# A change to a kernel

A Trainium2 kernel in raw Bass. Each change is traced through the code before it is run; then its result is given, and at the end why.

## The inputs

From the reference program:

~~~python
kernel_name = 'mk_metaformer_d2_conv_nchw512_r4_7f288f'
~~~

The reference program's inputs, by name, type and shape:

~~~text
x: float32 [8, 128, 16, 16]
L0_conv_w_qkv: float32 [384, 128, 1, 1]
L0_conv_w_dw: float32 [384, 1, 5, 5]
L0_conv_w_pw: float32 [384, 8, 1, 1]
L0_conv_w_proj: float32 [128, 256, 1, 1]
L0_conv_bn_gamma: float32 [128]
L0_conv_bn_beta: float32 [128]
L0_conv_bn_mean: float32 [128]
L0_conv_bn_var: float32 [128]
L0_ffn_gate_w: float32 [8, 128]
L0_ffn_w1: float32 [8, 128, 512]
L0_ffn_b1: float32 [8, 512]
L0_ffn_w2: float32 [8, 512, 128]
L0_ffn_b2: float32 [8, 128]
L1_conv_wq: float32 [128, 128]
L1_conv_bq: float32 [128]
L1_conv_wk: float32 [128, 128]
L1_conv_bk: float32 [128]
L1_conv_wv: float32 [128, 128]
L1_conv_bv: float32 [128]
L1_conv_wo: float32 [128, 128]
L1_conv_bo: float32 [128]
L1_ffn_router_w: float32 [16, 128]
L1_ffn_gate_w: float32 [16, 128, 256]
L1_ffn_up_w: float32 [16, 128, 256]
L1_ffn_down_w: float32 [16, 256, 128]
~~~

## The kernel

This version passes the check below. Parts that the changes do not touch are left out, as marked.

~~~python
from contextlib import ExitStack
import concourse.bass as bass
from concourse import mybir
F32 = mybir.dt.float32
F16 = mybir.dt.float16
I32 = mybir.dt.int32
ALU = mybir.AluOpType
ACT = mybir.ActivationFunctionType
AX = mybir.AxisListType
C = 128
B, HW = 8, 16
S = HW * HW
T = B * S
CH = 512
NCH = T // CH
TT = T // 128
# ... lines 17 to 20 left out
NG = 3 * C // G8
GT = C // G8
NH = C // HD
# ... lines 24 to 33 left out
E1, F1 = 16, 256
# ... lines 35 to 40 left out
NB = 2 * T // 128
def item_count(experts):
    return NB + experts - 1
NI0, NI1 = item_count(E0), item_count(E1)
def turned_by(n):
    return min(NB, 1 + 3 * n // 2)
ATT_SCALE = float(C) ** -0.5
V_BANKS = (6, 7, 2, 3)
P_BANKS = (3, 6)
MASKED = -1e30
def metaformer(nc, x, w_qkv, w_dw, w_pw, w_proj, bn_gamma, bn_beta, bn_mean, bn_var,
               gate_w, w1, b1, w2, b2, wq, bq, wk, bk, wv, bv, wo, bo,
               router_w, gate_ws, up_ws, down_ws, out):
    x_v = x.rearrange("b c h w -> c b (h w)")
    out_v = out.rearrange("b c h w -> c b (h w)")
    tok_dram = [nc.dram_tensor(f"tok{r}", (T, C), F32, kind="Internal").ap() for r in range(2)]
    y_dram = [nc.dram_tensor(f"y{r}", (2 * T, C), F32, kind="Internal").ap() for r in range(2)]
    ctx = ExitStack()
    with ctx:
        def sb(name, shape, dt=F32, own=ctx):
            return own.enter_context(nc.sbuf_tensor(name, shape, dt))
        def sem(name):
            return ctx.enter_context(nc.semaphore(name))
        bank = [ctx.enter_context(nc.psum_tensor(f"bank{i}", [128, CH], F32)) for i in range(8)]
        ident = sb("ident", [128, 128])
        center = sb("center", [128, 128])
        mean_w = sb("mean_w", [128, 1])
        ones = sb("ones", [128, 128])
# ... lines 69 to 74 stand in the diff
        item_id = sb("item_id", [128, NI1])
        passed = sb("passed", [128, NI1, E1 - 1])
        blk16 = sb("blk16", [128, 128])
        rank = sb("rank", [128, E1])
        eps = sb("eps", [128, 3])
        act_scratch = sb("act_scratch", [128, 1])
        (W_Q, W_K, W_V, W_P0, W_P1, W_AQ, W_AK, W_AV, W_AO, W_SM) = range(10)
        wT = sb("wT", [128, 10, 128])
        SM = {n: i for i, n in enumerate(
            ["gamma", "beta", "mean", "var", "bq", "bk", "bv", "bo"])}
        ROUT0, ROUT1 = 8, 8 + E0
        B1ROW = ROUT1 + E1
        SMROWS = B1ROW + E0 * M0
        bn = sb("bn", [128, 4])
        def vec(name):
            return wT[:, W_SM, SM[name]:SM[name] + 1]
        xs = sb("xs", [128, T])
        wide = sb("wide", [128, 2 * T])
        xn, xc = wide[:, 0:T], wide[:, T:2 * T]
        y_acc = wide
        ln_sq = sb("ln_sq", [128, T])
        ln_r = sb("ln_r", [128, 2, TT])
        ln_diag = sb("ln_diag", [128, 2, 4, 128])
        tok_ss = sb("tok_ss", [128, TT])
        tok_std = sb("tok_std", [128, TT])
        tok_lg = sb("tok_lg", [128, TT, E1])
# ... lines 101 to 107 stand in the diff
        item = sb("item", [128, 5, NI1])
# ... lines 109 to 116 stand in the diff
        token = [sb(f"token{r}", [128, NB], I32) for r in range(2)]
        items = [sb(f"items{r}", [1, 2, NI1 + 1], I32) for r in range(2)]
        place_of = sb("place_of", [128, NB], I32)
        conv_ctx = ExitStack()
        cmap = sb("cmap", [128, 3, GT, HW * B], F32, conv_ctx)
        cw = sb("cw", [128, CWR, GU, KS, 128], F32, conv_ctx)
        conv_out = sb("conv_out", [128, 2, GU, HW * B], F32, conv_ctx)
        dw_band = sb("dw_band", [128, KS, NG, HW], F32, conv_ctx)
        pw_in = sb("pw_in", [128, G8, NG], F32, conv_ctx)
        heads_raw = [sb(f"heads{t}", [128, HW, HW, B], F32, conv_ctx) for t in range(3)]
        q_relu = sb("q_relu", [128, HW, HW, B], F32, conv_ctx)
        heads_agg = [heads_raw[0]] + [t[:, :].rearrange("p (x y b) -> p x y b", x=HW, y=HW) for t in (xn, ln_sq)]
        kvT = sb("kvT", [128, 2, 4, 132], F32, conv_ctx)
        kvm = sb("kvm", [128, B, 128 + NH], F32, conv_ctx)
        den = sb("den", [128, 2, 2, 2, NH], F32, conv_ctx)
        att_rows = sb("att_rows", [128, 2, 2, 128], F32, conv_ctx)
        wraw = sb("wraw", [128, 10, 128], F32, conv_ctx)
        dw_raw = sb("dw_raw", [NG, G8, KS, KS], F32, conv_ctx)
        pw_raw = sb("pw_raw", [NG, G8, G8], F32, conv_ctx)
        dw_t = sb("dw_t", [128, KS, NG], F32, conv_ctx)
        pw_t = sb("pw_t", [G8, G8, NG], F32, conv_ctx)
        band = sb("band", [128, HW, G8, HW], F32, conv_ctx)
# ... lines 139 to 143 left out
        sq_q = sb("sq_q", [128, T], F32, mid_ctx)
        sq_k = sb("sq_k", [128, T], F32, mid_ctx)
# ... lines 146 to 153 left out
        w_down0 = sb("w_down0", [128, E0 * M0 * C], F32, moe_ctx)
        b2_all = sb("b2_all", [128, E0 * C], F32, moe_ctx)
        hot_ctx = ExitStack()
        place_hot = sb("place_hot", [128, 128, 2 * TT], F16, hot_ctx)
        block_val = sb("block_val", [128, NB, 2 * TT], F16, hot_ctx)
        block_hot = sb("block_hot", [128, NB, 2 * TT], F16, hot_ctx)
        hot_ctx.close()
        x_cols = sb("x_cols", [128, NB * 128], F32, moe_ctx)
        x_rows = sb("x_rows", [128, RING, C], F32, moe_ctx)
        y_part = sb("y_part", [128, 2, C], F32, moe_ctx)
# ... lines 164 to 166 left out
        w_up1 = sb("w_up1", [128, E1 * 2 * F1], F32, moe_ctx)
        w_down1 = sb("w_down1", [128, E1 * 2 * C], F32, moe_ctx)
# ... lines 169 to 181 left out
        tables = sem("tables")
# ... lines 183 to 194 left out
        rt_chain, rt_diff, rt_exp = sem("rt_chain"), sem("rt_diff"), sem("rt_exp")
        router_mm, router_out = sem("router_mm"), sem("router_out")
        tok_logits, tok_sqd = sem("tok_logits"), sem("tok_sqd")
        tok_root, tok_scale = sem("tok_root"), sem("tok_scale")
        rt_mask, rt_prefix, rt_place, rt_value = sem("rt_mask"), sem("rt_prefix"), sem("rt_place"), sem("rt_value")
        rt_weights, rt_totals, rt_tiles_in = sem("rt_weights"), sem("rt_totals"), sem("rt_tiles_in")
        acc_zero = sem("acc_zero")
        rt_inverse, rt_table = sem("rt_inverse"), sem("rt_table")
        rows_mm, rows_copied = sem("rows_mm"), sem("rows_copied")
# ... lines 204 to 236 left out
        def build_weights(engine, u, i):
# ... lines 238 to 242 left out
            engine.tensor_tensor(
                cw[:, u % CWR, i, :, :].rearrange("p k (o x) -> p k o x", x=HW),
                pw_in[:, :, g].unsqueeze(1).unsqueeze(3).broadcast_to([128, KS, G8, HW]),
                dw_band[:, :, g, :].unsqueeze(2).broadcast_to([128, KS, G8, HW]),
                ALU.mult).then_inc(cw_built[i % 2], 1)
        IN_BOUNDS = "experts are counts of E - 1 comparisons, and a block is an item's number less its expert, kept in range"
# ... lines 249 to 251 left out
        def engine_values(which, table, most):
            return nc.values_load_multi_w_load_instructions(
                table, engines=(which,), min_val=0, max_val=most,
                skip_runtime_bounds_check_because=IN_BOUNDS)[1]
        ROW_BANKS = ((4, 5, 6, 7, 2, 3), (4, 5, 6, 2, 7, 3))
        def row_tile(r, i):
            n = C + (E0, E1)[r]
            return bank[ROW_BANKS[r][i // 3]][:, (i % 3) * n:(i % 3 + 1) * n]
        ROW_GROUPS = [range(3 * g, min(3 * g + 3, TT)) for g in range(6)]
# ... lines 261 to 263 left out
        def _(sp):
# ... lines 265 to 267 left out
            def rows_store(r):
                for c in range(NCH):
                    sp.wait_ge(rows_copied, TT * r + 4 * c + 4)
                    sp.dma_start(tok_dram[r][c * CH:(c + 1) * CH, :].rearrange("(t p) c -> p t c", p=128),
                                 chunk(ln_sq, c).rearrange("p (t c) -> p t c", c=C)).then_inc(rows_out[r], 16)
            def y_load(r):
                sp.wait_ge(moe[r].scattered, 16 * NB)
                for c in range(NCH):
                    for k, dst in enumerate((xc, ln_sq)):
                        sp.dma_start(chunk(dst, c).rearrange("p (t c) -> p t c", c=C),
                                     y_dram[r][k * T + c * CH:k * T + (c + 1) * CH, :]
# ... lines 279 to 283 left out
            for i, v in enumerate((bn_gamma, bn_beta, bn_mean, bn_var, bq, bk, bv, bo)):
                sp.dma_start(wraw[i:i + 1, W_SM, :], v.rearrange("(a n) -> a n", a=1)).then_inc(w_in, 16)
            sp.dma_start(wraw[ROUT0:ROUT0 + E0, W_SM, :], gate_w).then_inc(w_in, 16)
            sp.dma_start(wraw[ROUT1:ROUT1 + E1, W_SM, :], router_w).then_inc(w_in, 16)
# ... lines 288 to 312 left out
            sp.dma_start(w_down0[:, :].rearrange("p (e h) -> p e h", h=C), w2.rearrange("e (k p) h -> p (e k) h", p=128))\
                .then_inc(moe_w[0], 16)
            sp.wait_ge(x1_ready, NCH)
            sp.dma_start(b2_all[:, :], b2.rearrange("(a e) f -> a (e f)", a=1).broadcast_to([128, E0 * C]))\
                .then_inc(moe_w[0], 16)
            rows_store(0)
            w_up1_v = w_up1[:, :].rearrange("p (e g f) -> p e g f", e=E1, g=2)
            w_down1_v = w_down1[:, :].rearrange("p (e k h) -> p e k h", e=E1, k=2)
            for i in range(W1_LOADS):
                es = slice(i * E1 // W1_LOADS, (i + 1) * E1 // W1_LOADS)
# ... lines 323 to 337 left out
        def _(pool):
            pool.memset(ident[:, :], 0.0).then_inc(norm_consts, 1)
            pool.memset(center[:, :], -1.0 / C).then_inc(norm_consts, 1)
            pool.memset(mean_w[:, :], 1.0 / C).then_inc(norm_consts, 1)
            pool.memset(ones[:, :], 1.0).then_inc(norm_consts, 1)
            for i, v in enumerate((LN_C_EPS, LN_T_EPS, BN_EPS)):
# ... lines 344 to 347 left out
            pool.affine_select(out=center[:, :], in_=center[:, :], compare_op=ALU.not_equal, fill=1.0 - 1.0 / C,
# ... lines 349 to 359 left out
            pool.affine_select(out=band[0:G8 * KS, :, :, :], in_=band[0:G8 * KS, :, :, :], compare_op=ALU.is_ge, fill=0.0,
                               base=EDGE, pattern=[[-1, HW], [0, G8], [1, HW]], channel_multiplier=0)\
                .then_inc(consts, 1)
            pool.wait_ge(consts, 5)
            pool.affine_select(out=band[0:G8 * KS, :, :, :], in_=band[0:G8 * KS, :, :, :], compare_op=ALU.is_ge, fill=0.0,
                               base=KS - 1 - EDGE, pattern=[[1, HW], [0, G8], [-1, HW]], channel_multiplier=0)\
                .then_inc(consts, 1)
            pool.memset(blk16[:, :], 1.0).then_inc(att_consts, 1)
            pool.wait_ge(att_consts, 1)
            v = blk16[:, :].rearrange("p (g i) -> p g i", i=HD)
            pool.affine_select(out=v, in_=v, compare_op=ALU.is_ge, fill=0.0, base=0,
                               pattern=[[-HD, 128 // HD], [0, HD]], channel_multiplier=1).then_inc(att_consts, 1)
            pool.wait_ge(att_consts, 2)
            pool.affine_select(out=v, in_=v, compare_op=ALU.is_ge, fill=0.0, base=HD - 1,
                               pattern=[[HD, 128 // HD], [0, HD]], channel_multiplier=-1).then_inc(att_consts, 1)
            pool.memset(kvT[:, :, :, 128:129], 1.0).then_inc(kv_ones, 1)
            for e in range(E1):
                pool.memset(rank[:, e:e + 1], float(E1 - e)).then_inc(tables, 1)
            pool.memset(before[:, :], 1.0).then_inc(tables, 1)
            pool.wait_ge(tables, E1 + 1)
            pool.affine_select(out=before[:, :], in_=before[:, :], compare_op=ALU.is_gt, fill=0.0, base=0,
                               pattern=[[1, 128]], channel_multiplier=-1).then_inc(tables, 1)
            def table(out, pattern, base, step):
# ... lines 383 to 388 stand in the diff
            table(item_id[:, :], [[1, NI1]], 0, 0)
# ... lines 390 to 396 stand in the diff
                               base=TT, pattern=[[-128, 2], [TT, E1]], channel_multiplier=-1).then_inc(tables, 1)
            pool.wait_ge(band_out, 9)
            for u in range(len(UNITS)):
                for i in (0, 2):
                    build_weights(pool, u, i)
            def moe_pool(r, E):
                m = moe[r]
# ... lines 404 to 410 stand in the diff
                    pool.indirect_dma_start(
# ... lines 412 to 418 stand in the diff
                        out=y_dram[r], in_=y_acc[:, s * C:(s + 1) * C], in_offset=None,
                        out_offset=bass.IndirectOffsetOnAxis(ap=dest[r][:, s:s + 1], axis=0))\
                        .then_inc(m.scattered, 16)
            moe_pool(0, E0)
            moe_pool(1, E1)
        @block.scalar
        def _(act):
            def tile_rows(w):
                return w.rearrange("(h t d) k -> t h d k", t=3, d=HD)
            qkv_rows = tile_rows(w_qkv.rearrange("o i h w -> o (i h w)"))
            for t in ORDER:
                act.dma_start(wraw[:, W_Q + t, :], qkv_rows[t]).then_inc(qkv_in, 16)
            def load_table(func):
                act.activation(act_scratch[:, :], eps[:, 0:1], func)
            def ln_roots(n, e, between=None):
                load_table(ACT.Sqrt)
                for c in range(NCH):
                    act.wait_ge(ln_cent, NCH * n + c + 1)
                    act.activation(chunk(ln_sq, c), bank[c][:, :], ACT.Square).then_inc(ln_sqd, 1)
                if between:
                    between()
# ... lines 440 to 444 left out
            def turn_dw():
                act.wait_ge(qkv_in, 16 * 5)
                act.activation(dw_row[:, :, :, :].rearrange("g k i c -> g i k c"), dw_raw[:, :, :, :], ACT.Copy)\
                    .then_inc(dw_rows_in, 1)
            ln_roots(0, 0, turn_dw)
            def heads(n, t):
                for c in range(NCH):
                    act.wait_ge(qkv_mm, NCH * n + c + 1)
                    src = bank[c][:, :].rearrange("p (b y x) -> p b y x", b=2, y=HW)
                    def to(m):
                        return m[:, :, :, 2 * c:2 * c + 2].rearrange("p x y b -> p b y x")
                    if t == 0:
                        act.activation(to(q_relu), src, ACT.Relu).then_inc(q_relued, 1)
                    act.activation(to(heads_raw[t]), src, ACT.Copy).then_inc(head_a, 1)
            heads(0, ORDER[0])
            for k in range(9):
                act.wait_ge(band_mm, k + 1)
                if k < 8:
                    act.activation(dw_band[:, :, :, 2 * k:2 * k + 2].rearrange("p k g x -> p x (k g)"),
                                   bank[4 + k % 4][:, 0:2 * KS * NG].rearrange("p (x n) -> p x n", x=2),
                                   ACT.Copy).then_inc(band_out, 1)
                else:
                    act.activation(pw_in[:, :, :].rearrange("p o g -> p (o g)"), bank[4][:, 0:G8 * NG],
                                   ACT.Copy).then_inc(band_out, 1)
# ... lines 469 to 472 left out
            def kv_copy(h, b):
# ... lines 474 to 479 left out
                src = bank[2 + i % 2][:, :].rearrange("p (j q) -> p j q", j=4)
                act.activation(kvT[:, i % 2, 0:2, 0:128], src[:, 0:2, :], ACT.Relu)
                act.activation(kvT[:, i % 2, 2:4, 0:128], src[:, 2:4, :], ACT.Copy).then_inc(kv_copied, 1)
            def att_copy(h, b):
                i = h * B + b
                act.wait_ge(att_turned, i + 1)
                act.activation(att[h][:, b * S:(b + 1) * S].rearrange("p (y x) -> p x y", x=HW),
                               bank[4 + (i + 1) % 2][:, S:2 * S].rearrange("p (x y) -> p x y", x=HW),
                               ACT.Copy).then_inc(att_out, 1)
            for s in range(GU * len(UNITS)):
# ... lines 490 to 496 left out
                if u == LAST:
# ... lines 498 to 501 left out
                    act.activation(conv_out[:, LAST % 2, i, :], bank[(LAST + i) % 2][:, i * 128:(i + 1) * 128],
                                   ACT.Relu if UNITS[LAST][0] == 0 else ACT.Copy).then_inc(conv_copied, 1)
                    if i == GU - 1:
                        act.wait_ge(conv_copied, LAST + GU)
                        conv_send(act, LAST, i, 1, 2)
                elif s % GU == GU - 1:
                    act.wait_ge(conv_mm, u + 1)
                    if u >= 2:
                        act.wait_ge(conv_sent[u % 2], 16 * GU * (u // 2))
                    act.activation(conv_out[:, u % 2, :, :], bank[u % 2][:, :].rearrange("p (g n) -> p g n", g=GU),
                                   ACT.Relu if UNITS[u][0] == 0 else ACT.Copy).then_inc(conv_copied, 1)
                    act.wait_ge(conv_copied, u + 1)
                    for i in (0, 2):
                        conv_send(act, u, i)
            for b in range(B):
                att_copy(1, b)
            def token_scales(r):
                E = (E0, E1)[r]
                load_table(ACT.Sqrt)
                def squares(tiles):
                    for i in tiles:
                        act.activation(ln_sq[:, i * 128:(i + 1) * 128], row_tile(r, i)[:, 0:C], ACT.Square,
                                       accum_out=tok_ss[:, i:i + 1]).then_inc(tok_sqd, 1)
                def roots(h):
                    act.wait_ge(tok_sqd, TT * r + 8 * h + 8)
                    act.activation(tok_std[:, 8 * h:8 * h + 8], tok_ss[:, 8 * h:8 * h + 8], ACT.Sqrt,
# ... lines 528 to 556 stand in the diff
                        if n % LOADS == 0:
                            es = item_load(act, mybir.EngineType.Activation, r, EXPERT, n, NI, E - 1)
                        e = es[n % LOADS]
                        if n >= 3:
                            act.wait_ge(m.up, n - 2)
                        act.activation(w_block[:, n % 3, :], w_up0[:, bass.ds(e * F0, F0)], ACT.Copy).then_inc(m.w, 1)
                    for k in range(turned_by(n - 1) if n else 0, turned_by(n)):
                        act.wait_ge(m.turned, k + 1)
                        act.activation(x_cols[:, k * 128:(k + 1) * 128], bank[k % 2][:, 0:128], ACT.Copy)\
                            .then_inc(m.x_copied, 1)
                    if n >= 1:
                        j = n - 1
                        if r == 0:
                            act.wait_ge(m.h_in, j + 1)
                            if j >= 2:
                                act.wait_ge(m.down, j - 1)
                            act.activation(h_cols[:, j % 2, :], h_in[:, j % 2, :], ACT.Gelu_apprx_tanh)\
                                .then_inc(m.act, 1)
                        else:
                            act.wait_ge(m.up, j + 1)
                            if j >= 2:
                                act.wait_ge(m.h_in, j - 1)
                            act.activation(h_in[:, j % 2, 0:F1], bank[2 + j % 2][:, 0:F1], ACT.Silu)\
                                .then_inc(m.act, 1)
            def weigh_first(r):
                act.wait_ge(rt_weights, r + 1)
                for i in range(TT):
                    if i % 4 == 0:
                        act.wait_ge(y_in[i // 4], 32 * (r + 1))
                    act.activation(xc[:, i * 128:(i + 1) * 128], xc[:, i * 128:(i + 1) * 128], ACT.Copy,
# ... lines 587 to 594 left out
            for c in range(NCH):
                for j, (dst, b) in enumerate(((sq_q, "bq"), (sq_k, "bk"))):
# ... lines 597 to 599 left out
            for i in range(B + 2):
                if i < B:
                    st = sq_st[:, i % 3, :, :]
                    act.wait_ge(sq_max, i + 1)
                    act.activation(st[:, 1, :], st[:, 0, :], ACT.Copy, scale=-ATT_SCALE).then_inc(sq_nmax, 1)
# ... lines 605 to 611 left out
                if i >= 2:
# ... lines 613 to 616 left out
                    act.activation(sq_pT[:, k % 2, :, :],
                                   bank[P_BANKS[k % 2]][:, :].rearrange("p (m n) -> p m n", m=2),
                                   ACT.Copy).then_inc(sq_copied, 1)
# ... lines 620 to 622 left out
            moe_act(1, E1, NI1)
            weigh_first(1)
        @block.vector
        def _(dve):
            def ln_scale(n, between=None):
# ... lines 628 to 630 left out
                for c in range(NCH + 1):
                    if c == 2 and between:
                        between()
                    if c < NCH:
# ... lines 635 to 637 left out
                        dve.reciprocal(inv, std).then_inc(ln_inv, 1)
# ... lines 639 to 641 left out
                        dve.tensor_tensor(ln_diag[:, c % 2, :, :],
                                          ident[:, :].unsqueeze(1).broadcast_to([128, 4, 128]),
                                          inv.unsqueeze(2).broadcast_to([128, 4, 128]), ALU.mult)\
                            .then_inc(ln_inv, 1)
                    if c >= 1:
                        g = NCH * n + c - 1
                        dve.wait_ge(ln_spread, g + 1)
                        dve.tensor_tensor(chunk(xn, c - 1), chunk(xc, c - 1), bank[3 + c][:, :], ALU.mult)\
# ... lines 650 to 667 left out
            def mask(h, b):
# ... lines 669 to 673 left out
                dve.tensor_tensor(kvm[:, b, 0:128], kv[:, 0:128], blk16[:, :], ALU.mult)
                dve.tensor_scalar(kvm[:, b, 128:128 + NH], blk16[:, 0:128:HD], kv[:, 128:129], None,
                                  ALU.mult).then_inc(kv_masked, 1)
            def divide(h, b):
# ... lines 678 to 681 left out
                dve.tensor_scalar(d0, nd[:, :, 128:128 + NH], DIV_EPS, None, ALU.add).then_inc(den_step, 1)
                dve.wait_ge(den_step, 2 * i + 1)
                dve.reciprocal(d1, d0).then_inc(den_step, 1)
# ... lines 685 to 687 left out
                dve.tensor_tensor(att_rows[:, i % 2, :, :].rearrange("p j (h d) -> p j h d", d=HD),
                                  nd[:, :, 0:128].rearrange("p j (h d) -> p j h d", d=HD),
                                  d1.unsqueeze(3).broadcast_to([128, 2, NH, HD]), ALU.mult)\
# ... lines 691 to 696 left out
            for s in range(GU * len(UNITS)):
                if s == 2:
                    dve.wait_ge(router_mm, 1)
                    dve.tensor_copy(tok_w[:, 0, C:C + E0], bank[7][:, 0:E0])
                    dve.tensor_copy(tok_w[:, 1, C:C + E1], bank[7][:, E0:E0 + E1]).then_inc(router_out, 1)
                    for i in range(2):
                        dve.tensor_copy(tok_w[:, i, 0:C], center[:, :]).then_inc(router_out, 1)
# ... lines 704 to 712 left out
            dve.reciprocal(bn[:, 1:2], bn[:, 0:1]).then_inc(bn_step, 1)
            dve.wait_ge(bn_step, 2)
            dve.tensor_tensor(bn[:, 2:3], vec("gamma"), bn[:, 1:2], ALU.mult).then_inc(bn_step, 1)
            dve.wait_ge(bn_step, 3)
            dve.tensor_tensor(bn[:, 3:4], vec("mean"), bn[:, 2:3], ALU.mult).then_inc(bn_step, 1)
            dve.wait_ge(bn_step, 4)
            dve.tensor_tensor(bn[:, 3:4], vec("beta"), bn[:, 3:4], ALU.subtract).then_inc(bn_step, 1)
            dve.wait_ge(bn_step, 5)
            dve.tensor_scalar(xs[:, :], xs[:, :], bn[:, 3:4], None, ALU.add).then_inc(bn_step, 1)
            for n in range(B + 4):
                if n >= 5 and n % 2 == 1:
                    c = (n - 5) // 2
                    dve.wait_ge(proj_mm, c + 1)
                    if c == 0:
                        dve.wait_ge(bn_step, 6)
                    dve.scalar_tensor_tensor(out=chunk(xs, c), in0=bank[c][:, :], scalar=bn[:, 2:3],
                                             in1=chunk(xs, c), op0=ALU.mult, op1=ALU.add).then_inc(x1_ready, 1)
                if n < B:
                    divide(1, n)
            n_rt = [0]
            def step(ins):
# ... lines 734 to 785 stand in the diff
                for k in range(2):
# ... lines 787 to 796 stand in the diff
                end_at = ends[:, 0:E - 1].unsqueeze(1).broadcast_to([128, NI, E - 1])
                step(dve.tensor_tensor(gone, end_at, passed[:, 0:NI, 0:E - 1], ALU.is_lt))
                step(dve.tensor_reduce(e_f, gone, AX.X, ALU.add))
                dve.tensor_copy(items[r][:, EXPERT, 0:NI], item[0:1, 0, 0:NI]).then_inc(rt_table, 1)
# ... lines 801 to 811 stand in the diff
                e_f, b_f, first, count, mask = (item[:, i, 0:NI] for i in range(5))
                end_at = ends[:, 0:E - 1].unsqueeze(1).broadcast_to([128, NI, E - 1])
                step(dve.tensor_scalar(first, b_f, 128.0, col_id[:, :], ALU.mult, ALU.add))
                step(dve.tensor_tensor(gone, end_at, first.unsqueeze(2).broadcast_to([128, NI, E - 1]), ALU.is_le))
                step(dve.tensor_reduce(count, gone, AX.X, ALU.add))
                step(dve.tensor_tensor(mask, count, e_f, ALU.is_equal))
            def pair_weights(r):
                ex, sm = rv[:, 3, :], rv[:, 5, :]
                dve.wait_ge(rt_exp, r + 1)
                step(dve.tensor_scalar(sm, ex, 1.0, None, ALU.add))
                step(dve.reciprocal(pair_w[:, 0, :], sm))
                dve.tensor_tensor(pair_w[:, 1, :], ex, pair_w[:, 0, :], ALU.mult).then_inc(rt_weights, 1)
            def moe_vector(r, E, NI, w_up):
                m = moe[r]
                UP = (F0, 2 * F1)[r]
                dve.wait_ge(moe_w[r], 16 * (3, 3 * W1_LOADS)[r])
                e, at = {}, {}
                dve.wait_ge(rt_table, 4 * (r + 1))
                dve.wait_ge(acc_zero, r + 1)
                for n in range(NI + 3):
                    if n == 2:
                        item_masks(r, E)
                    if n == 5:
                        pair_weights(r)
                    if n < NI:
                        j = n
                        if j % LOADS == 0:
                            for i, v in enumerate(item_load(dve, mybir.EngineType.DVE, r, EXPERT, j, NI, E - 1)):
# ... lines 840 to 844 left out
                    if 0 <= n - 1 < NI:
                        j = n - 1
                        if r == 0:
# ... lines 848 to 850 left out
                            dve.tensor_tensor(h_in[:, j % 2, :].rearrange("p (k s) -> p k s", k=M0),
                                              bank[2 + j % 2][:, :].rearrange("p (k s) -> p k s", k=M0),
                                              wT[:, W_SM, bass.ds(e[j] * M0 + B1ROW, M0)].unsqueeze(2)
                                              .broadcast_to([128, M0, 128]), ALU.add).then_inc(m.h_in, 1)
                        else:
# ... lines 856 to 858 left out
                            dve.tensor_tensor(h_cols[:, j % 2, 0:F1], h_in[:, j % 2, 0:F1],
                                              bank[2 + j % 2][:, F1:2 * F1], ALU.mult).then_inc(m.h_in, 1)
                    if n >= 3:
                        j = n - 3
                        if j % LOADS == 0:
                            for i, v in enumerate(item_load(dve, mybir.EngineType.DVE, r, BLOCK, j, NI, (NB - 1) * C)):
# ... lines 865 to 867 left out
                        acc = y_acc[:, bass.ds(at.pop(j), C)]
# ... lines 869 to 871 left out
                        if r == 0:
                            part = y_part[:, j % 2, :]
                            dve.tensor_tensor(part, bank[6 + j % 2][:, 0:C], b2_all[:, bass.ds(ej * C, C)], ALU.add)\
                                .then_inc(m.part, 1)
                            dve.wait_ge(m.part, j + 1)
                        else:
                            part = bank[6 + j % 2][:, 0:C]
                        dve.scalar_tensor_tensor(out=acc, in0=part, scalar=mask, in1=acc, op0=ALU.mult, op1=ALU.add)\
                            .then_inc(m.y, 1)
            def moe_sum(r):
                dve.wait_ge(rt_weights, r + 1)
                for c in range(NCH + 1):
                    for i in range(4 * c, min(4 * c + 4, TT)):
                        rows = slice(i * 128, (i + 1) * 128)
                        dve.wait_ge(y_weighed, TT * r + i + 1)
                        dve.scalar_tensor_tensor(out=xc[:, rows], in0=ln_sq[:, rows], scalar=pair_w[:, 1, i:i + 1],
                                                 in1=xc[:, rows], op0=ALU.mult, op1=ALU.add).then_inc(y_added, 1)
                    if c >= 1:
                        dve.wait_ge(y_turned, NCH * r + c)
                        dve.tensor_tensor(chunk(xs, c - 1), chunk(xs, c - 1), bank[c - 1][:, :], ALU.add)\
# ... lines 892 to 900 left out
            for i in range(B + 6):
                if i < B:
                    dve.wait_ge(sq_s, i + 1)
                    dve.tensor_reduce(sq_st[:, i % 3, 0, :], bank[i % 3][:, :].rearrange("p (j m) -> p j m", j=2),
                                      AX.X, ALU.max).then_inc(sq_max, 1)
                if 1 <= i <= B:
# ... lines 907 to 909 left out
                    dve.reciprocal(st[:, 3, :], st[:, 2, :]).then_inc(sq_inv, 1)
# ... lines 911 to 913 left out
                    for j in range(2):
                        dve.tensor_scalar(sq_pn[:, k % 2, j, :], sq_p[:, k % 3, j, :],
                                          st[:, 3, j:j + 1], None, ALU.mult).then_inc(sq_norm, 1)
                if 3 <= i < B + 3:
                    k = i - 3
                    dve.wait_ge(sq_mm, k + 1)
                    dve.tensor_scalar(sq_o[:, k, :], bank[4 + k % 2][:, 0:S], vec("bv"), None, ALU.add)\
                        .then_inc(sq_out, 1)
                if i >= 7 and i % 2 == 1:
                    c = (i - 7) // 2
                    dve.wait_ge(wo_mm, c + 1)
                    dve.scalar_tensor_tensor(out=chunk(xs, c), in0=bank[7][:, :], scalar=vec("bo"),
                                             in1=chunk(xs, c), op0=ALU.add, op1=ALU.add).then_inc(x3_ready, 1)
            router(1, E1)
            moe_vector(1, E1, NI1, w_up1)
            moe_sum(1)
        @block.tensor
        def _(pe):
            pe.wait_ge(norm_consts, 9)
            def keep_clock(b, n):
                for _ in range(n):
                    pe.matmul(bank[b][:, :], ident[:, :], ones[:, :].unsqueeze(1).broadcast_to([128, 4, 128]),
                              start=True, stop=True)
            def layer_norm(n, ready, before=None, between=None, after=None):
# ... lines 938 to 945 left out
                for s in range(NCH + LAG + 1):
# ... lines 947 to 955 left out
                    if c == 0:
                        keep_clock(7, 1)
# ... lines 958 to 1054 left out
            pe.matmul(bank[7][:, 0:E0 + E1], center[:, :], wT[:, W_SM, ROUT0:ROUT0 + E0 + E1], start=True, stop=True)\
                .then_inc(router_mm, 1)
            pe.wait_ge(router_out, 1)
            for s in range(GU * len(UNITS)):
                if s in STEPS:
# ... lines 1060 to 1063 left out
                    for lag, stage in enumerate(stages[0:4 if h == 0 else 2]):
# ... lines 1065 to 1104 left out
            def token_norm(r, ready, E):
                pe.wait_ge(router_out, 3)
                for g, tiles in enumerate(ROW_GROUPS):
                    for i in tiles:
                        if i % 4 == 0:
                            pe.wait_ge(*ready(i // 4))
                        mm = pe.matmul(row_tile(r, i), xs[:, i * 128:(i + 1) * 128], tok_w[:, r, 0:C + E],
                                       start=True, stop=True)
                    mm.then_inc(rows_mm, 1)
                keep_clock(0, 2)
                slots(r, E)
            def slots(r, E):
                nh = TT * E // 128
                pe.wait_ge(rt_mask, r + 1)
                for h in range(nh):
                    mm = pe.matmul(bank[0][:, h * 128:(h + 1) * 128],
                                   chosen[:, 8 * h:8 * h + 8, :].rearrange("p e t -> p (e t)"), ones16[:, :],
                                   start=True, stop=True)
                mm.then_inc(rt_totals, 1)
                pe.matmul(bank[1][:, 0:TT * E], before[:, :], chosen[:, 0:E, :].rearrange("p e t -> p (e t)"),
                          start=True, stop=False)
                pe.wait_ge(rt_tiles_in, r + 1)
                for g in range(nh):
                    for h in range(g + 1):
                        pe.matmul(bank[1][:, g * 128:(g + 1) * 128], tiles_in[:, h, :],
                                  (before if g == h else ones16)[:, :], start=False, stop=(h == nh - 1))
                for h in range(nh):
                    mm = pe.matmul(bank[1][:, 256:256 + E], tiles_in[:, h, :], end_cols[:, h, 0:E],
                                   start=(h == 0), stop=(h == nh - 1))
                mm.then_inc(rt_prefix, 1)
                pe.wait_ge(rt_value, r + 1)
                for i in range(2 * TT):
                    if i % TT == 0:
                        pe.wait_ge(rt_place, 2 * r + i // TT + 1)
# ... lines 1139 to 1145 stand in the diff
                UP = (F0, 2 * F1)[r]
                pe.wait_ge(rt_table, 4 * (r + 1))
                pe.wait_ge(moe_w[r], 16 * (3, 3 * W1_LOADS)[r])
                pe.wait_ge(rows_copied, TT * (r + 1))
                e, at = {}, {}
                for n in range(NI + 3):
                    if 0 <= n - 1 < NI:
                        j = n - 1
                        if j % LOADS == 0:
                            for i, v in enumerate(item_load(pe, mybir.EngineType.PE, r, BLOCK, j, NI, (NB - 1) * 128)):
                                at[j + i] = v
                        pe.wait_ge(m.w, j + 1)
                        pe.wait_ge(m.x_copied, min(j + 1, NB))
                        if j >= 2:
                            pe.wait_ge(m.h_in, j - 1)
                        for i in range(UP // 128):
                            mm = pe.matmul(bank[2 + j % 2][:, i * 128:(i + 1) * 128],
                                           w_block[:, j % 3, i * 128:(i + 1) * 128],
                                           x_cols[:, bass.ds(at[j], 128)],
                                           start=True, stop=True)
                        mm.then_inc(m.up, 1)
                        at.pop(j)
# ... lines 1168 to 1172 left out
                    if n >= 3:
                        j = n - 3
                        if j % LOADS == 0:
                            for i, v in enumerate(item_load(pe, mybir.EngineType.PE, r, EXPERT, j, NI, E - 1)):
# ... lines 1177 to 1181 left out
                        for i in range(K):
                            mm = pe.matmul(bank[6 + j % 2][:, 0:C], h_cols[:, j % 2, i * 128:(i + 1) * 128],
                                           w_down[:, bass.ds(ej * (K * C) + i * C, C)],
                                           start=(i == 0), stop=(i == K - 1))
                        mm.then_inc(m.down, 1)
            def y_columns(r):
                def turn(c):
                    if c == 0 and r == 0:
                        pe.wait_ge(y_in[0], 32)
                        keep_clock(7, 2)
# ... lines 1192 to 1258 left out
            token_norm(1, lambda c: (x3_ready, c + 1), E1)
            moe_tensor(1, E1, NI1, w_down1)
# ... lines 1261 to 1267 left out
def kernel(**inputs):
# ... lines 1269 to 1278 left out
    args.append(nc.dram_tensor("out_dram", (B, C, HW, HW), F32, kind="ExternalOutput").ap())
# ... lines 1280 to 1282 left out
~~~

## The check

Each version is built for the chip and then run in the instruction-level simulator with its race detector on. The run must end, and the outputs must be finite and agree with the reference within bounds. A version can fail by a data race, a semaphore race, a deadlock, NaN or inf, wrong values, a read of memory that it has not written, or a refusal by the build. The simulator fills memory that was never written with NaN and refuses most reads of bytes that still belong to an earlier tile. The race detector takes semaphore waits and drains, with what follows from them, as order. Queue order serves between TensorE's matmuls and transposes, except in the row-tile case below; on another engine it does not order a compute instruction's write after an earlier compute instruction's read, whatever the distance. It also counts as data races, when nothing orders them, two engines on one PSUM bank and 32-partition quadrant, reads included; two matmuls from different row tiles of one tiling mode into one bank and quadrant; and two Pool instructions in which different Q7 cores both read or both write the same 16 partitions, the cores being counted from each operand's start partition. A wait on an engine's compute instruction covers its earlier compute instructions. Most reads of SBUF or PSUM bytes last written under another tensor's name are refused, padding included.

## Change 1, to the kernel above

~~~diff
--- before.py
+++ after.py
@@ -69,6 +69,8 @@
         before = sb("before", [128, 128], F16)
         ones16 = sb("ones16", [128, 128], F16)
         place_id = sb("place_id", [128, 128, 2 * TT], F16)
+        block_id = sb("block_id", [128, NB, 2 * TT], F16)
+        low_high = sb("low_high", [128, 2, 2 * TT], I32)
         pair_id = sb("pair_id", [128, 2, TT], F16)
         tok_w = sb("tok_w", [128, 2, C + E1])
         end_cols = sb("end_cols", [128, 2, E1], F16)
@@ -101,7 +103,7 @@
         tok_inv = sb("tok_inv", [128, TT])
         att = [xc, ln_sq]
         rt = [sb(f"rt{i}", [128, TT, E1]) for i in range(3)]
-        hots = sb("hots", [128, 2, TT, E1])
+        hots = sb("hots", [128, 2, E1, TT])
         chosen = sb("chosen", [128, E1, TT], F16)
         tiles_in = sb("tiles_in", [128, 2, 128], F16)
         ends = sb("ends", [128, E1])
@@ -109,8 +111,8 @@
         beyond = sb("beyond", [128, NI1, E1 - 1])
         col_id = sb("col_id", [128, 1])
         rv = sb("rv", [128, 8, TT])
-        slot_f = sb("slot_f", [128, 2, TT])
-        slot_i = sb("slot_i", [128, 3, 2, TT], I32)
+        slot_i = sb("slot_i", [128, 2 * TT], I32)
+        slot_parts = sb("slot_parts", [128, 2, 2 * TT], I32)
         place = sb("place", [128, 2, 2, TT], F16)
         pair_w = sb("pair_w", [128, 2, TT])
         dest = [sb(f"dest{r}", [128, NB], I32) for r in range(2)]
@@ -383,6 +385,9 @@
                 pool.iota(out, pattern, base=base, channel_multiplier=step,
                           allow_small_or_imprecise_dtypes=True).then_inc(tables, 1)
             table(place_id[:, :, :], [[1, 128], [0, 2 * TT]], 0, 0)
+            table(block_id[:, :, :], [[128, NB], [0, 2 * TT]], 0, 0)
+            table(low_high[:, 0, :], [[0, 2 * TT]], 127, 0)
+            table(low_high[:, 1, :], [[0, 2 * TT]], (NB - 1) * 128, 0)
             table(pair_id[:, 0, :], [[128, TT]], 0, 1)
             table(pair_id[:, 1, :], [[128, TT]], -T, 1)
             table(col_id[:, :], [[0, 1]], 0, 1)
@@ -390,7 +395,7 @@
             table(passed[:, :, :], [[128, NI1], [-128, E1 - 1]], 0, 0)
             pool.memset(ones16[:, :], 1.0).then_inc(tables, 1)
             pool.memset(end_cols[:, :, :], 1.0).then_inc(tables, 1)
-            pool.wait_ge(tables, E1 + 10)
+            pool.wait_ge(tables, E1 + 13)
             pool.affine_select(out=passed[:, :, :], in_=passed[:, :, :], compare_op=ALU.is_ge, fill=1e6,
                                base=NB - 1, pattern=[[-1, NI1], [1, E1 - 1]], channel_multiplier=0).then_inc(tables, 1)
             pool.affine_select(out=end_cols[:, :, :], in_=end_cols[:, :, :], compare_op=ALU.is_gt, fill=0.0,
@@ -404,7 +409,7 @@
                 pool.wait_ge((x1_ready, x3_ready)[r], NCH)
                 pool.memset(y_acc[:, :], 0.0).then_inc(acc_zero, 1)
                 pool.wait_ge(rows_out[r], 16 * NCH)
-                pool.wait_ge(rt_table, 4 * r + 3)
+                pool.wait_ge(rt_table, 4 * r + 1)
                 for j in range(NB):
                     if j >= RING:
                         pool.wait_ge(m.turned, j - RING + 1)
@@ -412,7 +417,7 @@
                         out=x_rows[:, j % RING, :], out_offset=None, in_=tok_dram[r],
                         in_offset=bass.IndirectOffsetOnAxis(ap=token[r][:, j:j + 1], axis=0))\
                         .then_inc(m.gathered[j % RING], 16)
-                pool.wait_ge(rt_table, 4 * r + 4)
+                pool.wait_ge(rt_table, 4 * r + 2)
                 for s in range(NB):
                     pool.wait_ge(m.y, s + E)
                     pool.indirect_dma_start(
@@ -528,29 +533,24 @@
                                    scale=1.0 / C, bias=eps[:, 1:2]).then_inc(tok_root, 1)
                 for g, tiles in enumerate(ROW_GROUPS):
                     act.wait_ge(rows_mm, 6 * r + g + 1)
-                    a, n = tiles[0], len(tiles)
-                    src = bank[ROW_BANKS[r][g]][:, 0:n * (C + E)].rearrange("p (t q) -> p t q", t=n)
-                    act.activation(tok_lg[:, a:a + n, 0:E], src[:, :, C:C + E], ACT.Copy).then_inc(tok_logits, 1)
-                    if g < 4:
-                        squares(tiles)
+                    squares(tiles)
                     if g == 3:
                         roots(0)
-                squares(range(12, TT))
                 roots(1)
             def router_exp(r):
                 act.wait_ge(rt_diff, r + 1)
                 act.activation(rv[:, 3, :], rv[:, 2, :], ACT.Exp).then_inc(rt_exp, 1)
             def token_rows(r):
                 for i in range(TT):
-                    if i % 8 == 0:
-                        act.wait_ge(tok_scale, 2 * r + i // 8 + 1)
+                    if i == 0:
+                        act.wait_ge(tok_scale, r + 1)
                     act.activation(ln_sq[:, i * 128:(i + 1) * 128], row_tile(r, i)[:, 0:C], ACT.Copy,
                                    scale=tok_inv[:, i:i + 1]).then_inc(rows_copied, 1)
             def moe_act(r, E, NI):
                 m = moe[r]
                 if r == 0:
                     act.wait_ge(moe_w[0], 48)
-                    act.wait_ge(rt_table, 1)
+                    act.wait_ge(rt_table, 3)
                 load_table((ACT.Gelu_apprx_tanh, ACT.Silu)[r])
                 for n in range(NI + 1):
                     if r == 0 and n < NI:
@@ -734,52 +734,58 @@
                 n_rt[0] += 1
                 ins.then_inc(rt_chain, 1)
                 dve.wait_ge(rt_chain, n_rt[0])
-            def token_inverse(r, h):
-                dve.wait_ge(tok_root, 2 * r + h + 1)
-                dve.reciprocal(tok_inv[:, 8 * h:8 * h + 8], tok_std[:, 8 * h:8 * h + 8]).then_inc(tok_scale, 1)
+            def token_inverse(r):
+                dve.wait_ge(tok_root, 2 * r + 2)
+                dve.reciprocal(tok_inv[:, :], tok_std[:, :]).then_inc(tok_scale, 1)
             def router(r, E):
                 l2, eq, sc = (t[:, :, 0:E] for t in rt)
-                oh1, oh2 = (hots[:, k, :, 0:E] for k in range(2))
+                oh1, oh2 = (hots[:, k, 0:E, :].rearrange("p e t -> p t e") for k in range(2))
                 lg = tok_lg[:, :, 0:E]
-                m1, m2, d = (rv[:, i, :] for i in range(3))
+                m1, d = rv[:, 0, :], rv[:, 2, :]
                 mx = rv[:, 4, :]
                 def per_e(v):
                     return v.unsqueeze(2).broadcast_to([128, TT, E])
                 rk = rank[:, 0:E].unsqueeze(1).broadcast_to([128, TT, E])
+                for g, tiles in enumerate(ROW_GROUPS):
+                    a, n = tiles[0], len(tiles)
+                    dve.wait_ge(rows_mm, 6 * r + g + 1)
+                    src = bank[ROW_BANKS[r][g]][:, 0:n * (C + E)].rearrange("p (t q) -> p t q", t=n)
+                    dve.tensor_copy(tok_lg[:, a:a + n, 0:E], src[:, :, C:C + E]).then_inc(tok_logits, 1)
                 dve.wait_ge(tok_logits, 6 * (r + 1))
                 if r == 0:
-                    dve.wait_ge(tables, 12 + E1)
-                for src, top, oh in ((lg, m1, oh1), (l2, m2, oh2)):
-                    step(dve.tensor_reduce(top, src, AX.X, ALU.max))
-                    step(dve.tensor_tensor(eq, src, per_e(top), ALU.is_equal))
-                    step(dve.tensor_tensor(sc, eq, rk, ALU.mult))
+                    dve.wait_ge(tables, 15 + E1)
+                step(dve.tensor_reduce(m1, lg, AX.X, ALU.max))
+                step(dve.tensor_tensor(eq, lg, per_e(m1), ALU.subtract))
+                for oh in (oh1, oh2):
+                    if oh is oh2:
+                        step(dve.scalar_tensor_tensor(out=l2, in0=oh1, scalar=MASKED, in1=eq,
+                                                      op0=ALU.mult, op1=ALU.add))
+                        step(dve.tensor_reduce(d, l2, AX.X, ALU.max))
+                        step(dve.tensor_tensor(l2, l2, per_e(d), ALU.subtract))
+                    step(dve.scalar_tensor_tensor(out=sc, in0=(eq if oh is oh1 else l2), scalar=0.0, in1=rk,
+                                                  op0=ALU.is_ge, op1=ALU.mult))
                     step(dve.tensor_reduce(mx, sc, AX.X, ALU.max))
                     step(dve.tensor_tensor(oh, sc, per_e(mx), ALU.is_equal))
-                    if oh is oh1:
-                        step(dve.scalar_tensor_tensor(out=l2, in0=oh1, scalar=MASKED, in1=lg,
-                                                      op0=ALU.mult, op1=ALU.add))
-                dve.tensor_tensor(chosen[:, 0:E, :].rearrange("p e t -> p t e"), oh1, oh2, ALU.add).then_inc(rt_mask, 1)
-                step(dve.tensor_tensor(d, m2, m1, ALU.subtract))
+                dve.tensor_tensor(chosen[:, 0:E, :], hots[:, 0, 0:E, :], hots[:, 1, 0:E, :], ALU.add).then_inc(rt_mask, 1)
+                token_inverse(r)
+                dve.wait_ge(tok_scale, r + 1)
+                dve.tensor_tensor(d, d, tok_inv[:, :], ALU.mult).then_inc(rt_diff, 1)
                 nh = TT * E // 128
                 dve.wait_ge(rt_totals, r + 1)
                 dve.tensor_copy(tiles_in[:, 0:nh, :], bank[0][:, 0:nh * 128].rearrange("p (h q) -> p h q", h=nh))\
                     .then_inc(rt_tiles_in, 1)
-                token_inverse(r, 0)
                 dve.wait_ge(rt_prefix, r + 1)
-                step(dve.tensor_copy(ends[:, 0:E], bank[1][:, 256:256 + E]))
-                slot = bank[1][:, 0:TT * E].rearrange("p (e t) -> p t e", e=E)
-                for k, oh in enumerate((oh1, oh2)):
-                    dve.tensor_tensor(oh, oh, slot, ALU.mult).then_inc(rt_chain, 1)
-                    n_rt[0] += 1
-                dve.wait_ge(rt_chain, n_rt[0])
-                step(dve.tensor_reduce(slot_f[:, :, :], hots[:, :, :, 0:E], AX.X, ALU.add))
-                step(dve.tensor_copy(slot_i[:, 0, :, :], slot_f[:, :, :]))
-                step(dve.tensor_scalar(slot_i[:, 1, :, :], slot_i[:, 0, :, :], 127, None, ALU.bitwise_and))
-                step(dve.tensor_scalar(slot_i[:, 2, :, :], slot_i[:, 0, :, :], 7, None, ALU.arith_shift_right))
-                step(dve.tensor_copy(place[:, :, :, :], slot_i[:, 1:3, :, :]))
+                slot = bank[1][:, 0:TT * E].rearrange("p (e t) -> p e t", e=E)
+                both = hots[:, :, 0:E, :]
+                step(dve.tensor_tensor(both, both, slot.unsqueeze(1).broadcast_to([128, 2, E, TT]), ALU.mult))
+                step(dve.tensor_reduce(slot_i[:, :].rearrange("p (k t) -> p k t", k=2),
+                                       both.rearrange("p k e t -> p k t e"), AX.X, ALU.max))
+                step(dve.tensor_tensor(slot_parts[:, :, :], slot_i[:, :].unsqueeze(1).broadcast_to([128, 2, 2 * TT]),
+                                       low_high[:, :, :], ALU.bitwise_and))
+                step(dve.tensor_copy(place[:, :, :, :].rearrange("p h k t -> p h (k t)"), slot_parts[:, :, :]))
                 def pairs(t, n):
                     return t.rearrange("p k t -> p (k t)").unsqueeze(1).broadcast_to([128, n, 2 * TT])
-                step(dve.tensor_tensor(block_hot[:, 0:NB, :], place_id[:, 0:NB, :], pairs(place[:, 1, :, :], NB),
+                step(dve.tensor_tensor(block_hot[:, 0:NB, :], block_id[:, :, :], pairs(place[:, 1, :, :], NB),
                                        ALU.is_equal))
                 dve.tensor_tensor(block_val[:, 0:NB, :], block_hot[:, 0:NB, :], pairs(pair_id[:, :, :], NB),
                                   ALU.mult).then_inc(rt_value, 1)
@@ -787,10 +793,12 @@
                     dve.tensor_tensor(place_hot[:, :, k * TT:(k + 1) * TT], place_id[:, :, k * TT:(k + 1) * TT],
                                       place[:, 0, k, :].unsqueeze(1).broadcast_to([128, 128, TT]),
                                       ALU.is_equal).then_inc(rt_place, 1)
-                    if k == 0:
-                        token_inverse(r, 1)
-                dve.wait_ge(tok_scale, 2 * (r + 1))
-                dve.tensor_tensor(d, d, tok_inv[:, :], ALU.mult).then_inc(rt_diff, 1)
+                step(dve.tensor_copy(ends[:, 0:E], bank[1][:, 256:256 + E]))
+                dve.wait_ge(rt_inverse, r + 1)
+                s = bank[0][:, 0:NB]
+                step(dve.tensor_copy(place_of[:, :], s))
+                dve.tensor_scalar(token[r][:, :], place_of[:, :], T - 1, None, ALU.bitwise_and).then_inc(rt_table, 1)
+                dve.tensor_scalar(dest[r][:, :], place_of[:, :], 2 * T - 1, None, ALU.bitwise_and).then_inc(rt_table, 1)
                 NI = item_count(E)
                 gone = beyond[:, 0:NI, 0:E - 1]
                 e_f, b_f, first, count, mask = (item[:, i, 0:NI] for i in range(5))
@@ -801,11 +809,6 @@
                 step(dve.tensor_tensor(b_f, item_id[:, 0:NI], e_f, ALU.subtract))
                 dve.tensor_scalar(items[r][:, BLOCK, 0:NI], item[0:1, 1, 0:NI], float(NB - 1), 128.0, ALU.min, ALU.mult)\
                     .then_inc(rt_table, 1)
-                dve.wait_ge(rt_inverse, r + 1)
-                s = bank[0][:, 0:NB]
-                step(dve.tensor_copy(place_of[:, :], s))
-                dve.tensor_scalar(token[r][:, :], place_of[:, :], T - 1, None, ALU.bitwise_and).then_inc(rt_table, 1)
-                dve.tensor_scalar(dest[r][:, :], place_of[:, :], 2 * T - 1, None, ALU.bitwise_and).then_inc(rt_table, 1)
             def item_masks(r, E):
                 NI = item_count(E)
                 gone = beyond[:, 0:NI, 0:E - 1]
@@ -1139,7 +1142,8 @@
                     mm = pe.matmul(bank[0][:, 0:NB], place_hot[:, :, i], block_val[:, 0:NB, i],
                                    start=(i == 0), stop=(i == 2 * TT - 1))
                 mm.then_inc(rt_inverse, 1)
-                keep_clock(1, 2)
+                pe.wait_ge(rows_copied, TT * (r + 1))
+                keep_clock(4, 2)
             def moe_tensor(r, E, NI, w_down):
                 m = moe[r]
                 K = (M0, 2)[r]
~~~

### Trace

1. Hunks in order.
- H1: new SBUF tensors `block_id` [128, NB, 2*TT] F16 and `low_high` [128, 2, 2*TT] I32.
- H2: `hots` becomes [128, 2, E1, TT].
- H3: `slot_f` goes; `slot_i` [128, 32] I32 and `slot_parts` [128, 2, 32] I32.
- H4: three more `table` iotas on Pool, each incrementing `tables`.
- H5: Pool wait `tables` E1+10 becomes E1+13.
- H6, H7: Pool waits on `rt_table` become 4r+1 and 4r+2.
- H8: ScalarE loses the `tok_lg` copy; `squares` runs for every group in the loop; `token_rows` waits `tok_scale` r+1; `moe_act` waits `rt_table` 3.
- H9: VectorE gains the `tok_lg` copies out of `bank[ROW_BANKS[r][g]]`; top-2 rewritten; one `token_inverse`; slot arithmetic rewritten; `tables` wait 15+E1.
- H10, H11: the `ends` copy and the `token`/`dest` writes move ahead of the `items` writes.
- H12: TensorE waits `rows_copied`, and `keep_clock(1, 2)` becomes `keep_clock(4, 2)`.

2. Shapes and space. T = 2048, TT = 16, NB = 32. `block_id` takes 32·32·2 = 2048 bytes per partition, `low_high` 256. `slot_f` (128) plus old `slot_i` (384) give way to 128 + 256. Net growth is about 2.1 KiB. Several allocations are left out, so the total cannot be formed.

3. Count of `tables`. Sixteen `rank` memsets, the `before` memset and its select give E1+2. Old tables: `place_id`, two `pair_id`, `col_id`, `item_id`, `passed` give E1+8; two memsets give E1+10, matching the old constant. Three more give E1+13, and the two selects give E1+15. Both new constants equal full counts. VectorE first reads `block_id` and `low_high` after `dve.wait_ge(tables, 15 + E1)`, so both are written under their names first.

4. Values of the new tables. `block_id` holds 0, 128, ..., 3968. These are multiples of 128 with at most five significant bits, exact in F16. Masks are 127 and 31·128 = 3968 = 0xF80; slots run 0 to 4095, so the two ands give the low seven bits and the block times 128. The comparison against `block_id` matches the old comparison of `slot >> 7` against 0..31.

5. Order of `rt_table`. New order per round: `token` 4r+1, `dest` 4r+2, EXPERT items 4r+3, BLOCK items 4r+4. All increments come from VectorE. Pool gathers read `token` after 4r+1 and scatters read `dest` after 4r+2. ScalarE loads EXPERT after 3. TensorE and VectorE wait for 4(r+1). Each reader is covered.

6. Does the new `tok_lg` copy share a PSUM bank with ScalarE? TensorE in `token_norm` increments `rows_mm` once per group, so round 0 runs 1 to 6. ScalarE: `act.wait_ge(rows_mm, 6 * r + g + 1)` then `squares(tiles)`, which reads `row_tile(r, i)[:, 0:C]`, that is `bank[ROW_BANKS[r][i // 3]]`. VectorE: `dve.wait_ge(rows_mm, 6 * r + g + 1)` then `dve.tensor_copy(tok_lg[...], src[:, :, C:C + E])` with `src` in `bank[ROW_BANKS[r][g]]`.
- g = 0, r = 0: both wait for `rows_mm` 1. ScalarE reads bank 4 for tiles 0, 1, 2; VectorE reads the logit columns of bank 4. All 128 partitions, so all four quadrants.
- g = 3: both wait for 4, both read bank 7.
- g = 5: both wait for 6, both read bank 3 for tile 15.

7. Does any wait order the two? Within the loop ScalarE waits only on `rows_mm` and, in `roots(0)`, on its own `tok_sqd`. It never waits on `tok_logits`. VectorE's loop waits only on `rows_mm`; its first wait on a ScalarE increment of this phase is `tok_root` in `token_inverse`, long after the six copies. No ordering shows in the reverse direction either: for ScalarE's squares to precede the copies, `router` would have to start after `tok_sqd` or `tok_root`, and the diff shows `router` from its `def` to the loop with no such wait. The lines that call `router(0, E0)` are left out; for round 1 the printed `router(1, E1)` follows directly on the `x3_ready` loop. In the old code ScalarE alone read these banks, and VectorE read only `tok_lg` in SBUF after `tok_logits`. The Trainium skill, PSUM — Partial Sum Buffer, states that ScalarE and VectorE on one bank and quadrant collide, read against read included and at disjoint columns too. The check counts this pairing as a data race. It first arises on bank 4 at g = 0 of round 0 and is unordered on every schedule.

8. VectorE after the copies. `dve.wait_ge(tok_logits, 6 * (r + 1))` covers the six copies before the reduce reads `lg`. Each top-2 instruction is a `step`. `eq = lg - m1`, and `is_ge 0` marks the maximum; `l2` masks it; `d` = m2 − m1; `l2 - d` marks the second. The in-place `d * tok_inv` follows the stepped read of `d` and the `tok_scale` wait. `tok_scale` is now one per round, matching `r + 1` on both engines.

9. Deadlock? `token_inverse` needs `tok_root` 2r+2, which needs only `rows_mm` 6r+6 and ScalarE's squares. TensorE's new `rows_copied` wait comes after `rt_inverse` is issued; `token_rows` needs `tok_scale`, which VectorE raises before waiting on `rt_totals`. The order of `router_exp` and `token_rows` on ScalarE is left out; either order is met, since `rt_diff` also precedes the `rt_totals` wait. No cycle shows.

10. In-place multiply of `both`. The `chosen` add reads `hots` and increments `rt_mask`; TensorE waits on it, and VectorE waits on `rt_totals` and `rt_prefix` before writing `both`. Ordered through TensorE. The reduce by max of nonnegative slots times a one-hot gives the slot. Its output is I32; the Trainium skill does not say whether `tensor_reduce` may write I32 from F32, so the verdict does not rest on it.

11. Banks 1 and 4. The `ends` copy now reads bank 1 after `rt_place` is raised, and `keep_clock` has left bank 1. The copy is stepped before the `rt_table` increments that `moe_tensor` waits on at 4(r+1), so later TensorE use of bank 1 follows it. Bank 4 is written by `keep_clock(4, 2)` after `rows_copied` TT(r+1), which follows `tok_scale`, which follows VectorE's copies. ScalarE's reads in `token_rows` likewise follow those copies through `tok_scale`. These accesses are ordered.

12. Weighing. Counts, values and waits agree everywhere except step 7. A refusal by the build, for space or for the I32 reduce, would come earlier but is not shown by the printed lines. The unordered ScalarE and VectorE reads of bank 4 in round 0 are certain. The forecast is a data race by PSUM bank conflict.

Verdict before the run: it fails with a data race (chance of passing: 6 in 100).

### Result

The version failed with a data race.

~~~text
PsumBankConflict: PSUM bank conflict (core 0): Activation READ(bank4) and the earlier DVE READ(bank4) both use PSUM bank 4, partitions 0-31, and nothing orders them: the earlier instruction is DVE instruction #140 and engine Activation is only synchronized with DVE instructions through #137.
Prior Instruction I-2403 : DVE TensorCopy wait:S[rows_mm]>=1 out=[dt.float32@tok_lg_set:[[256, 128], [16, 3], [1, 8]]] in=[dt.float32@bank4_set+128:[[512, 128], [136, 3], [1, 8]]]  update:S[tok_logits]++1
Current Instruction I-1106 : ACT Activation wait:S[rows_mm]>=1 out=[dt.float32@ln_sq_set:[[2048, 128], [1, 128]], dt.float32@tok_ss_set:[[16, 128], [1, 1]]] in=[dt.float32@bank4_set:[[512, 128], [1, 128]], 0, 1, 0] func=ActivationFunctionType.Square  update:S[tok_sqd]++1
~~~

## Trying a fix

Steps 6 and 7 found this: DVE TensorCopy I-2403 and ACT Square I-1106 both read bank 4 after only `rows_mm` 1. The repair must order all six bank pairs; a ScalarE wait on `tok_logits` does so while keeping the copy on VectorE.

~~~diff
--- before.py
+++ after.py
@@ -534,4 +534,5 @@
                 for g, tiles in enumerate(ROW_GROUPS):
                     act.wait_ge(rows_mm, 6 * r + g + 1)
+                    act.wait_ge(tok_logits, 6 * r + g + 1)
                     squares(tiles)
                     if g == 3:
~~~

VectorE raises `tok_logits` once per group after its copy, so count 6r + g + 1 orders each copy before that group's squares. The following copy may overlap the squares, but in another bank. No memory is added. A deadlock would need VectorE to await squares before its copies; the printed router does not, though its round 0 call is left out. The remaining risk is a later fault, such as the F32 to I32 reduce or a value bound, hidden by the early stop. Chance of passing: 85 in 100.

The patched version passed the check.

The run confirms that the wait on `tok_logits` orders each copy before the squares on its bank; it was not run on a chip. It cures the fault. The kept `rows_mm` wait adds no order, since each copy itself waits on it. Given up is that a group's squares can start before its copy is complete; the overlap of the two on one bank is what the rule forbids. VectorE could instead wait on `tok_sqd`. The forecast says openly that the round 0 call is left out.

## Why change 1 failed

The rule: two engines on one PSUM bank and 32-partition quadrant must be ordered, reads and disjoint columns included. The Trainium skill, PSUM — Partial Sum Buffer, states it. Before the change ScalarE made both reads itself. A chip would be harmed where the two reads overlap in time: by that page such a collision raises `PSUM_COLLISION` and colliding readers mostly get wrong data.

The trace in hindsight. Steps 6 and 7 decided it. Step 1 is wrong in one detail: the `ends` copy already stood ahead of the `items` writes and moves later, from just after the `rt_prefix` wait to after the `rt_place` increments, as step 11 says; of the lines it names, only the `token` and `dest` writes move ahead. Step 7 rested partly on the left-out call of `router(0, E0)`, step 9 on the left-out order of `router_exp` and `token_rows`, step 2 on left-out allocations. The runs settle the build doubts: space sufficed and the I32 output of `tensor_reduce` was accepted. The patched version differs only in ScalarE's added wait, so the counts of `tables`, `rt_table` and `tok_scale` hold in the simulator. The trace named no second fault, and the passing run showed none.

To carry over. When an access to PSUM moves to another engine while the first engine still uses the same bank and 32-partition quadrant, check that waits order one access after the other's completion, directly or through another engine, even if both are reads. A shared wait on the matmul's semaphore releases both together, and disjoint columns do not help.
